# A change to a kernel

A Trainium2 kernel in raw Bass. Each change is traced through the code before it is run; then its result is given, and at the end why.

## The inputs

From the reference program:

~~~python
kernel_name = 'mk_metaformer_d4_conv_nhwc128_r4_2532b5'
~~~

The reference program's inputs, by name, type and shape:

~~~text
x: float32 [1, 128, 128, 32]
L0_conv_ln_in_w: float32 [32]
L0_conv_ln_in_b: float32 [32]
L0_conv_Wga: float32 [32, 32]
L0_conv_bga: float32 [32]
L0_conv_Wla: float32 [32, 32]
L0_conv_bla: float32 [32]
L0_conv_Wgb: float32 [32, 32]
L0_conv_bgb: float32 [32]
L0_conv_Wlb: float32 [32, 32]
L0_conv_blb: float32 [32]
L0_conv_ln_o_w: float32 [32]
L0_conv_ln_o_b: float32 [32]
L0_conv_Wgo: float32 [32, 32]
L0_conv_bgo: float32 [32]
L0_conv_Wlo: float32 [32, 32]
L0_conv_blo: float32 [32]
L0_ffn_gate_w: float32 [16, 32]
L0_ffn_gate_b: float32 [16]
L0_ffn_weight1: float32 [16, 33, 128]
L0_ffn_weight2: float32 [16, 129, 32]
L1_conv_mask: float32 [1, 128, 128]
L1_conv_w_ap: float32 [32, 32]
L1_conv_b_ap: float32 [32]
L1_conv_w_ag: float32 [32, 32]
L1_conv_b_ag: float32 [32]
L1_conv_w_bp: float32 [32, 32]
L1_conv_b_bp: float32 [32]
L1_conv_w_bg: float32 [32, 32]
L1_conv_b_bg: float32 [32]
L1_conv_w_g: float32 [32, 32]
L1_conv_b_g: float32 [32]
L1_conv_w_z: float32 [32, 32]
L1_conv_b_z: float32 [32]
L1_conv_ln_in_w: float32 [32]
L1_conv_ln_in_b: float32 [32]
L1_conv_ln_out_w: float32 [32]
L1_conv_ln_out_b: float32 [32]
L1_ffn_W: float32 [32, 32]
L1_ffn_V: float32 [32, 32]
L1_ffn_gamma: float32 [32]
L1_ffn_beta: float32 [32]
L2_conv_W: float32 [9, 32, 32]
L2_ffn_W: float32 [32, 32]
L2_ffn_V: float32 [32, 32]
L2_ffn_gamma: float32 [32]
L2_ffn_beta: float32 [32]
L3_conv_norm_g: float32 [32]
L3_conv_norm_b: float32 [32]
L3_conv_w1: float32 [32, 64]
L3_conv_b1: float32 [64]
L3_conv_w2: float32 [32, 64]
L3_conv_b2: float32 [64]
L3_conv_wg: float32 [32, 32]
L3_conv_bg: float32 [32]
L3_conv_onorm_g: float32 [32]
L3_conv_onorm_b: float32 [32]
L3_conv_wo: float32 [32, 32]
L3_conv_bo: float32 [32]
L3_ffn_router_w: float32 [32, 8]
L3_ffn_router_b: float32 [8]
L3_ffn_expert_w: float32 [8, 32, 32]
L3_ffn_expert_b: float32 [8, 32]
~~~

## The kernel

This version passes the check below. Parts that the changes do not touch are left out, as marked.

~~~python
from contextlib import ExitStack
import concourse.bass as bass
from concourse import mybir
from concourse.alu_op_type import AluOpType as ALU
F32 = mybir.dt.float32
I32 = mybir.dt.int32
BF16 = mybir.dt.bfloat16
ACT = mybir.ActivationFunctionType
AX = mybir.AxisListType
N = 128
C = 32
G, S = 4, 32
NC = N * C
GC = G * C
BANK = 512
Q = 8
LAG = 2
LOADS = 4
SQ = S // Q
# ... lines 20 to 22 left out
SEGT = SEGI * N
E3 = 8
SLOTS = 4
# ... lines 26 to 32 stand in the diff
NCH = NC // CHUNK
# ... lines 34 to 47 stand in the diff
SCAN_COPIES = 36
FAR = 1.0e30
FIXED_TOL = 2.0 ** -22
# ... lines 51 to 53 left out
for _name, _count in (
    [(f"{l}_w", 160) for l in ("L0", "L1", "L3")] + [(f"{l}_wo", 32) for l in ("L0", "L1", "L3")]
    + [(f"{l}_{v}", 1) for l in ("L0", "L1", "L3") for v in ("lnw", "lnb", "low", "lob")]
    + [("gate", E0), ("gate_b", 1), ("conv", TAPS * C)]
    + [(f"{l}_{v}", n) for l in ("R1", "R2") for v, n in (("W", C), ("VT", C), ("gamma", 1), ("beta", 1))]
# ... lines 59 to 69 left out
NROW = _at
class Stage:
    def __init__(self, name, src, dst, scratch, eps, e2):
        self.name, self.s, self.at = name, {}, {}
        self.src, self.dst, self.scratch = src, dst, scratch
        self.eps, self.e2 = eps, e2
# ... lines 76 to 79 left out
        self.wbank = self.wcol = 0
def build(nc, x_d, par_d, row_d, mask_d, w1_d, w2_d, w2l_d, out_d):
    with ExitStack() as ctx:
        def sb(name, shape, dt=F32):
            return ctx.enter_context(nc.sbuf_tensor(name, shape, dt))
        def sem(name):
            return ctx.enter_context(nc.semaphore(name))
        XR = sb("x_rows", [N, NC])
        XC = sb("x_cols", [N, NC])
# ... lines 89 to 91 left out
        AB = sb("ab", [N, 2 * NC])
        BT = ZT
        GATE = sb("gate", [N, NC])
        SIG = sb("sig", [N, SLOTS, 2 * GC])
        TMP = sb("tmp", [N, 2, 2 * BANK])
        par = sb("par", [GC, NPAR])
        row = sb("row", [1, NROW])
        mask = sb("mask", [N, N])
        stats = sb("stats", [N, 4, N])
        moments = sb("moments", [N, Q, SQ * G, 3])
        ident = sb("ident", [N, N])
# ... lines 103 to 108 left out
        cent = sb("cent", [GC, GC])
        same32 = sb("same32", [N, G, C])
        same16 = sb("same16", [N, SEG, E0])
# ... lines 112 to 117 stand in the diff
        bo = {l: sb(f"bo_{l}", [N, C]) for l in TRIS}
        scaled = {l: sb(f"scaled_{l}", [GC, 5 * C]) for l in TRIS}
        wotmp = {l: sb(f"wotmp_{l}", [GC, GC + C]) for l in TRIS}
# ... lines 121 to 126 left out
        def bank(b, cols=BANK, n=1):
            return PSUM[:, b * BANK:b * BANK + (n - 1) * BANK + cols]
        def blocks(t):
            return t[:, 0:NC].rearrange("p (g s c) -> p g s c", g=G, s=S)
        def pcol(name, rows=GC):
            a, n = PAR[name]
            return par[0:rows, a:a + n]
        def prow(name):
            a, n = ROW[name]
            return row[0:1, a:a + n]
# ... lines 137 to 141 left out
        const_pool = sem("const_pool")
        const_dve = sem("const_dve")
        const_act = sem("const_act")
        X_LOADED = [[(x_in[q * LOADS // Q], 16 * G)] for q in range(Q)]
        families = {
            "norm": "moments:8 std:8 rstd:8 centred:8 z:8",
            "scale": "moments:8 std:8 rstd:8 z:8",
            "turn": "zt_ps:8 zt:8",
            "weights": "w_half:4 w_dve:4 w_pe:1",
            "ones": "one:8",
# ... lines 152 to 158 stand in the diff
        def stage(name, kinds, own="", src=None, dst=None, scratch=None, eps=0, e2=0.0):
            L = Stage(name, src, dst, scratch, eps, e2)
            for kind in kinds.split():
                if kind not in shared:
                    shared[kind] = [0, {}]
                    for word in families[kind].split():
                        shared[kind][1][word.split(":")[0]] = sem(f"{kind}_{word.split(':')[0]}")
                before, sems = shared[kind]
                shared[kind][0] += 1
                for word in families[kind].split():
                    key, n = word.split(":")
                    L.s[key], L.at[key] = sems[key], before * int(n)
            for key in own.split():
                L.s[key], L.at[key] = sem(f"{name}_{key}"), 0
# ... lines 173 to 176 left out
        t0 = stage("L0", "norm weights ones tri", "bt_ps bt_act bt_dve", src=XC, scratch=XR, eps=0, e2=EPS)
        f0 = stage("F0", "scale turn", "w_gate w_dve lg_ps lg_act pad best top neg cand_ps cand fin mk_ps mk sel exp esum tot_ps tot w wt_ps"
                   " wt_act wt_dve pool_ps pl plt_ps plt h_ps h o_ps outm_ps outm y_ps done", src=XC, eps=1, e2=0.0)
        t1 = stage("L1", "norm weights ones tri", src=XC, scratch=XR, eps=0, e2=EPS)
        r1 = stage("R1", "scale turn rec", "g_ps g_y0 g_y1 g_edge_ps g_edge g_turned", src=XC, eps=1, e2=0.0)
# ... lines 182 to 185 left out
        r2 = stage("R2", "scale turn rec", "g_ps g_y0 g_y1 g_edge_ps g_edge g_turned", src=XC, eps=1, e2=0.0)
        t3 = stage("L3", "norm weights ones tri", src=XC, scratch=XR, eps=0, e2=EPS)
        f3 = stage("F3", "norm ones turn", "w_dve w_pe rank hot rt_ps top diff sg e_ps e_mul e_half e_last e_quart e_sum done", src=XC, eps=1, e2=0.0)
# ... lines 189 to 191 left out
        t0.ready = X_LOADED
        f0.ready = x_chunks(t0)
        t1.ready = [[(f0.s["done"], min(2 * (q % 4) + 2 + SEGI * (q // 4), SEGI // 2))] for q in range(Q)]
        r1.ready = x_chunks(t1)
# ... lines 196 to 198 left out
        r2.ready = [turned(v2)] * Q
        t3.ready = x_chunks(r2)
        f3.ready = x_chunks(t3)
        for L in (t0, t1, t3, f3):
            L.function = ACT.Sigmoid
        f0.function = ACT.Exp
        f0.outputs_of, r1.outputs_of = t0, t1
        t3.banks_free = x_done(r2)
        f3.early_banks_free = [(t3.s["o_mul"], t3.at["o_mul"] + S // 4 - 2)]
        f3.banks_free = [(t3.s["o_mul"], t3.at["o_mul"] + S // 4)]
# ... lines 209 to 219 left out
        def ln_dve_step(dve, L, u):
            X4 = by_block(L.src) if L is sc else blocks(L.src).rearrange("p g s c -> p s g c")
            Z4 = by_block(Z)
            STD, RSTD = ln_parts()
            q, before = u, u - 1
# ... lines 225 to 242 left out
        def ln_act_step(act, L, u):
            STD, _ = ln_parts()
# ... lines 245 to 260 left out
        def ln_pool_step(pool, L, u):
            q = u - 1
            if 0 <= q < Q:
# ... lines 264 to 272 left out
                _, RSTD = ln_parts()
# ... lines 274 to 287 left out
        def warm_table(act, function):
            k = warmed[0]
            warmed[0] += 1
            if k == 0:
                act.wait_ge(const_pool, POOL_CONSTS)
            act.activation(warm_out[:, k:k + 1], onesf[0:1, 0:1], function)
        def turn_pe(pe, L, b, src, ps="zt_ps", act="zt_act", dve="zt_dve"):
# ... lines 295 to 299 left out
        def turn_copy(eng, L, b, dst, done, ps="zt_ps"):
# ... lines 301 to 312 left out
        def turn_z_pe(pe, L, b):
# ... lines 314 to 318 left out
            for k in range(4):
                m = pe.transpose(bank(b % 2)[:, k * N:(k + 1) * N], block_of(Z)(4 * b + k), ident[:, :])
# ... lines 321 to 324 left out
        def consts_pool(pool):
            pool.memset(ident[:, :], 0.0).then_inc(const_pool, 1)
            pool.wait_ge(const_pool, 1)
            pool.affine_select(out=ident[:, :], in_=ident[:, :], compare_op=ALU.not_equal, fill=1.0, base=0,
                               pattern=[[-1, N]], channel_multiplier=1).then_inc(const_pool, 1)
            pool.memset(shift[:, :], 0.0).then_inc(const_pool, 1)
            pool.wait_ge(const_pool, 3)
            pool.affine_select(out=shift[:, :], in_=shift[:, :], compare_op=ALU.not_equal, fill=1.0, base=C,
                               pattern=[[-1, N]], channel_multiplier=1).then_inc(const_pool, 1)
            for k, v in enumerate((EPS_C * EPS, EPS, EPS_C)):
                pool.memset(eps[:, k:k + 1], v).then_inc(const_pool, 1)
            pool.memset(onesf[:, :], 1.0).then_inc(const_pool, 1)
# ... lines 337 to 342 stand in the diff
            dve.tensor_reduce(d32[:, :], i3.rearrange("p (g c) -> p c g", g=G), AX.X, ALU.add).then_inc(const_dve, 1)
            dve.tensor_reduce(m4[:, :], i3.rearrange("p (g c) -> p g c", g=G), AX.X, ALU.add).then_inc(const_dve, 1)
            dve.tensor_reduce(d16[:, :], i3.rearrange("p (s e) -> p e s", e=E0), AX.X, ALU.add).then_inc(const_dve, 1)
            dve.tensor_reduce(m8[:, :], i3.rearrange("p (s e) -> p s e", e=E0), AX.X, ALU.add).then_inc(const_dve, 1)
            dve.wait_ge(const_dve, 4)
            g_c = [N, G, C]
            dve.tensor_scalar(cent[:, :].rearrange("p (g c) -> p g c", g=G), m4[:, :].unsqueeze(2).to_broadcast(g_c),
                              -1.0 / C, None, ALU.mult).then_inc(const_dve, 1)
            dve.wait_ge(const_dve, 5)
            dve.tensor_tensor(cent[:, :], cent[:, :], ident[:, :], ALU.add).then_inc(const_dve, 1)
            dve.tensor_scalar(same32[:, :, :], d32[:, :].unsqueeze(1).to_broadcast(g_c), 1.0 / G, None, ALU.mult)\
                .then_inc(const_dve, 1)
            dve.tensor_copy(same16[:, :, :], d16[:, :].unsqueeze(1).to_broadcast([N, SEG, E0])).then_inc(const_dve, 1)
            dve.tensor_copy(e16[:, :, :], d16[0:E0, :].unsqueeze(1).to_broadcast([E0, SEG, E0])).then_inc(const_dve, 1)
            dve.tensor_scalar(fold[:, :].rearrange("p (g c) -> p g c", g=G), m4[:, :].unsqueeze(2).to_broadcast(g_c),
                              d32[:, C - 1:C], -1.0, ALU.mult, ALU.mult).then_inc(const_dve, 1)
            dve.wait_ge(const_dve, 10)
            dve.tensor_tensor(fold[:, :], fold[:, :], ident[:, :], ALU.add).then_inc(const_dve, 1)
            dve.tensor_tensor(m2[:, :], m4[:, 0:2], m4[:, 2:4], ALU.add).then_inc(const_dve, 1)
# ... lines 362 to 370 left out
        TRI_W = 4
        def tri_weights1_dve(dve, L):
            l, sm = L.name, L.s["w_half"]
            dve.tensor_scalar(scaled[l][:, :], pcol(f"{l}_w"), pcol(f"{l}_lnw"), None, ALU.mult).then_inc(sm, 1)
            dve.tensor_scalar(wotmp[l][:, GC:], pcol(f"{l}_wo"), pcol(f"{l}_low"), None, ALU.mult).then_inc(sm, 1)
            dve.tensor_scalar(lnb_at[l][:, :], last[:, :, :].rearrange("p g c -> p (g c)"), pcol(f"{l}_lnb", C), None,
                              ALU.mult).then_inc(sm, 1)
            dve.wait_ge(sm, L.at["w_half"] + 2)
            dve.tensor_tensor(wotmp[l][:, 0:GC].rearrange("p (g c) -> p g c", g=G),
                              wotmp[l][:, GC:].unsqueeze(1).to_broadcast([GC, G, C]),
                              m4[:, :].unsqueeze(2).to_broadcast([GC, G, C]), ALU.mult).then_inc(sm, 1)
        def tri_weights2_dve(dve, L):
            l, sm = L.name, L.s["w_dve"]
            dve.wait_ge(L.s["w_pe"], L.at["w_pe"] + 1)
            dve.wait_ge(const_dve, DVE_CONSTS)
            dve.tensor_tensor(wp[l][:, :, :], bank(L.wbank)[:, 0:5 * C].unsqueeze(1).to_broadcast([GC, 2, 5 * C]),
                              m2[:, :].unsqueeze(2).to_broadcast([GC, 2, 5 * C]), ALU.mult).then_inc(sm, 1)
            dve.tensor_copy(bo[l][:, :], bank(L.wbank)[:, 160:192]).then_inc(sm, 1)
# ... lines 389 to 482 left out
        def tri_act(act, L, after):
# ... lines 484 to 501 left out
            def out_deviation(b):
                act.wait_ge(L.s["o_sum"], L.at["o_sum"] + b + 1)
                act.activation(stats[:, 0, 16 * b:16 * b + 16], stats[:, 2, 16 * b:16 * b + 16], ACT.Sqrt,
                               bias=eps[:, 1:2], scale=1.0 / C).then_inc(L.s["o_std"], 1)
# ... lines 506 to 649 left out
        def f0_pe(pe):
# ... lines 651 to 704 left out
            for e in range(E0):
                m = pe.matmul(bank(6)[0:C, 320 + e:321 + e], w2[:, e, :], hid[:, 1, e:e + 1], start=True, stop=True)
            m.then_inc(L.s["o_ps"], 1)
# ... lines 708 to 714 stand in the diff
                    pe.wait_ge(L.s["done"], L.at["done"] + b - 3)
                for k in range(2):
                    i = 2 * b + k
# ... lines 718 to 720 left out
        def f0_act(act):
            L = f0
            for b in range(4):
                act.wait_ge(L.s["lg_ps"], L.at["lg_ps"] + b + 1)
                act.activation(LOG[:, b * BANK:(b + 1) * BANK], bank(AS_FREED[b]), ACT.Identity, bias=pcol("gate_b"))\
                    .then_inc(L.s["lg_act"], 1)
            act.wait_ge(L.s["neg"], L.at["neg"] + 1)
            act.activation(PROB, LOG[:, 0:SEGT], ACT.Exp, bias=small[:, 0:1], accum_out=small[:, 1:2])\
# ... lines 729 to 743 left out
        def f0_dve(dve):
# ... lines 745 to 803 left out
            dve.tensor_reduce(pool32[:, :], PM.rearrange("p s c -> p c s"), AX.X, ALU.add).then_inc(L.s["pl"], 1)
            dve.wait_ge(L.s["pl"], L.at["pl"] + 2)
            dve.tensor_reduce(small[:, 7:8], pool32[:, :], AX.X, ALU.add).then_inc(L.s["pl"], 1)
# ... lines 807 to 812 left out
            dve.tensor_tensor(o2[:, :, :], bank(6)[0:C, 320:320 + E0].unsqueeze(1).to_broadcast([C, SEG, E0]),
                              w2l[:, :].unsqueeze(1).to_broadcast([C, SEG, E0]), ALU.add).then_inc(L.s["plt"], 1)
# ... lines 815 to 819 left out
            for b in range(SEGI // 2):
                dve.wait_ge(L.s["y_ps"], L.at["y_ps"] + b + 1)
                for k in range(2):
                    x = xi[:, 2 * b + k]
                    i = dve.tensor_tensor(x, x, bank(2 + b % 4)[:, k * SEG * C:(k + 1) * SEG * C]
                                          .rearrange("p (s c) -> p s c", s=SEG), ALU.add)
                i.then_inc(L.s["done"], 1)
                if b % 2:
                    ln_dve_step(dve, t1, b // 2)
            for u in range(SEGI // 4, LN_STEPS):
                ln_dve_step(dve, t1, u)
        Y = AB[:, 0:(N + 1) * S].rearrange("p (n s) -> p n s", s=S)
        inner = Y[:, CHUNK:N:CHUNK, :]
        old = sb("old", [GC, NCH_N - 1, S])
        moved = sb("moved", [GC, NCH_N, S])
        bns = sb("bns", [GC, 8, 6])
# ... lines 836 to 848 stand in the diff
            groups = m4[:, :].unsqueeze(2).to_broadcast(g_c)
            dve.tensor_reduce(w_cent[:, 0:1], w, AX.X, ALU.add).then_inc(L.s["w_sum"], 1)
            dve.tensor_tensor(W["vt"][:, :].rearrange("p (g c) -> p g c", g=G),
                              pcol(f"{L.name}_VT").unsqueeze(1).to_broadcast(g_c), groups, ALU.mult).then_inc(L.s["w_half"], 1)
# ... lines 853 to 874 stand in the diff
            def turn_y(b):
# ... lines 876 to 882 stand in the diff
                if b < 0:
                    continue
                wait_output_read(pe, L, b)
                pe.wait_ge(L.s["zt"], L.at["zt"] + b + 1)
                if b >= 6:
                    pe.wait_ge(L.s["wx"], L.at["wx"] + b - 5)
                pe.matmul(bank(AS_FREED[b % 6]), W["wraw"][:, :], ZTIME[:, :, 4 * b:4 * b + 4], start=True, stop=True)\
                    .then_inc(L.s["wx_ps"], 1)
# ... lines 891 to 916 stand in the diff
            pe.wait_ge(L.s["chk"], L.at["chk"] + 4)
            pe.transpose(bank(1)[0:1, 0:GC], mv[:, 10:11], ident[:, :]).then_inc(L.s["chk_ps"], 1)
            turn_y(2).then_inc(L.s["y_ps"], 1)
# ... lines 920 to 922 left out
            with pe.If(differs != 0):
                with pe.Fori(0, GENERAL_ROUNDS) as r:
                    for h in range(STREAMS):
                        pe.wait_ge(L.s[f"g_y{h}"], r * CHUNK + (L.at[f"g_y{h}"] + 1))
                    pe.matmul(bank(4, 1), shift[:, :], Y[:, N, S - 1:], start=True, stop=True)\
                        .then_inc(L.s["g_edge_ps"], 1)
                    with pe.Fori(0, CHUNK // 2) as pair:
                        for k in range(2):
                            for h in range(STREAMS):
                                if k == h == 0:
                                    pe.wait_ge(L.s["g_edge"], r * 2 + (L.at["g_edge"] + 2))
                                _, recur = rec_step(pe, L, pair * 2 + k, k, h)
                                pe.wait_ge(L.s[f"g_y{h}"], r * CHUNK + pair * 2 + (L.at[f"g_y{h}"] + k + 1))
                                recur().then_inc(L.s["g_ps"], 1)
                for h in range(STREAMS):
                    pe.wait_ge(L.s[f"g_y{h}"], L.at[f"g_y{h}"] + GENERAL_ROUNDS * CHUNK + 1)
                for b in range(4):
                    m = turn_y(b)
                m.then_inc(L.s["g_turned"], 1)
            for b in range(4, S // 4):
# ... lines 943 to 961 stand in the diff
                with act.Fori(0, GENERAL_ROUNDS) as r:
                    with act.Fori(0, CHUNK // 2) as pair:
                        for k in range(2):
                            for h in range(STREAMS):
# ... lines 966 to 975 stand in the diff
            dve.wait_ge(L.s["flag"], L.at["flag"] + 1)
            dve.tensor_scalar(flag_i[:, :], flag_f[:, :], bound, None, ALU.is_gt).then_inc(L.s["flag"], 1)
        def rec_dve(dve, L, after):
            W = rec_w[L.name]
            for b in range(8):
                dve.wait_ge(L.s["wx_ps"], L.at["wx_ps"] + b + 1)
                dve.bn_stats(bns[:, b, :], bank(AS_FREED[b % 6])).then_inc(L.s["wx"], 1)
            dve.wait_ge(L.s["wx"], L.at["wx"] + 8)
            dve.bn_aggr(mv[:, 0:2], bns[:, :, :].rearrange("p b k -> p (b k)")).then_inc(L.s["bn"], 1)
            dve.wait_ge(L.s["bn_ps"], L.at["bn_ps"] + 1)
# ... lines 986 to 1013 stand in the diff
            dve.wait_ge(L.s["edge_ps"], L.at["edge_ps"] + 2)
            dve.tensor_tensor(moved[:, 0, 0:1], bank(0, 1), Y[:, 0, 0:1], ALU.subtract).then_inc(L.s["chk"], 1)
            dve.wait_ge(L.s["chk"], L.at["chk"] + 3)
            dve.tensor_reduce(mv[:, 10:11], moved[:, :, :].rearrange("p b s -> p (b s)"), AX.X, ALU.max,
                              apply_absolute_value=True).then_inc(L.s["chk"], 1)
            set_flag(dve, L, bank(1)[0:1, 0:GC], FIXED_TOL)
            for h in range(STREAMS):
# ... lines 1021 to 1023 left out
            with dve.If(differs != 0):
                with dve.Fori(0, GENERAL_ROUNDS) as r:
                    dve.wait_ge(L.s["g_edge_ps"], L.at["g_edge_ps"] + r + 1)
                    dve.tensor_copy(Y[:, 0, 0:1], bank(4, 1)).then_inc(L.s["g_edge"], 1)
                    dve.tensor_copy(Y[:, 0, 1:], Y[:, N, 0:S - 1]).then_inc(L.s["g_edge"], 1)
# ... lines 1029 to 1038 left out
        NB = N // G
        ROWB = NB + 2
        RIN = GATE[:, :].rearrange("p (i n) -> p i n", i=N)
        SCN = AB[:, 0:(N + 1) * ROWB].rearrange("p (i n) -> p i n", n=ROWB)
        ends = SCN[:, 0:N:CHUNK, 1:1 + NB]
        kept = TMP[:, 0, 0:ROWCH * NB].rearrange("p (k n) -> p k n", n=NB)
        differ = TMP[:, 1, 0:ROWCH * NB]
        toep = sb("toep", [GC, 3, G, C])
        def scan_weights_pool(pool):
            pool.memset(toep[:, :, :, :], 0.0).then_inc(sc.s["w_dve"], 1)
            pool.wait_ge(sc.s["w_dve"], sc.at["w_dve"] + 1)
            pool.wait_ge(par_first, PAR_FIRST)
            a = PAR["conv"][0]
            for m in range(G):
                for b in range(3):
                    for mo in range(G):
                        tap = TAPS // 2 + G * (b - 1) + m - mo
                        if 0 <= tap < TAPS:
                            pool.tensor_copy(toep[m * C:(m + 1) * C, b, mo, :],
# ... lines 1058 to 1065 stand in the diff
            pool.memset(SCN[:, 0, :], 0.0).then_inc(L.s["pads"], 1)
# ... lines 1067 to 1073 stand in the diff
            turn_all_z_pe(pe, L)
            pe.wait_ge(L.s["pads"], L.at["pads"] + 2)
            pe.wait_ge(L.s["w_pool"], L.at["w_pool"] + SCAN_COPIES)
            def turn_rows(b):
# ... lines 1078 to 1097 stand in the diff
            turn_rows(1).then_inc(L.s["y_ps"], 1)
            pe.wait_ge(L.s["size"], L.at["size"] + 2)
            pe.matmul(bank(1)[0:1, 0:GC], mv[:, 11:12], ident[:, :], start=True, stop=False)
            pe.wait_ge(L.s["chk"], L.at["chk"] + 2)
            pe.matmul(bank(1)[0:1, 0:GC], mv[:, 10:11], ident[:, :], start=False, stop=True).then_inc(L.s["chk_ps"], 1)
# ... lines 1103 to 1106 left out
            with pe.If(differs != 0):
                with pe.Fori(0, GENERAL_SCANS) as r:
                    with pe.Fori(0, CHUNK // 2) as pair:
                        for k in range(2):
                            for h in range(STREAMS):
                                if k == h == 0:
                                    pe.wait_ge(L.s["g_row1"], r * CHUNK + (L.at["g_row1"] + 1))
                                pe.wait_ge(L.s[f"g_row{h}"], r * CHUNK + pair * 2 + (L.at[f"g_row{h}"] + k + 1))
                                step(pair * 2 + k, h).then_inc(L.s["g_conv"], 1)
                for h in range(STREAMS):
                    pe.wait_ge(L.s[f"g_row{h}"], L.at[f"g_row{h}"] + GENERAL_SCANS * CHUNK + 1)
# ... lines 1118 to 1120 left out
            for b in range(4, NB // 4):
                pe.wait_ge(L.s["done"], L.at["done"] + b - 3)
                turn_rows(b).then_inc(L.s["y_ps"], 1)
# ... lines 1124 to 1150 stand in the diff
            dve.wait_ge(L.s["row1"], L.at["row1"] + STEPS + 1)
            dve.tensor_tensor(differ.rearrange("p (k n) -> p k n", n=NB), kept, ends, ALU.subtract)\
                .then_inc(L.s["chk"], 1)
            dve.wait_ge(L.s["chk"], L.at["chk"] + 1)
            dve.tensor_reduce(mv[:, 10:11], differ, AX.X, ALU.max, apply_absolute_value=True).then_inc(L.s["chk"], 1)
            set_flag(dve, L, bank(1)[0:1, 0:GC], 0.0)
            for h in range(STREAMS):
# ... lines 1158 to 1160 left out
            with dve.If(differs != 0):
                with dve.Fori(0, GENERAL_SCANS) as r:
                    with dve.Fori(0, CHUNK // 2) as pair:
                        for k in range(2):
                            for h in range(STREAMS):
                                dve.wait_ge(L.s["g_conv"], r * (2 * CHUNK) + pair * 4 + (L.at["g_conv"] + 2 * k + h + 1))
                                row_step(pair * 2 + k, h).then_inc(L.s[f"g_row{h}"], 1)
                dve.wait_ge(L.s["g_turned"], L.at["g_turned"] + 1)
            for b in range(NB // 4):
                dve.wait_ge(L.s["y_ps"], L.at["y_ps"] + b + 1)
                x = XR[:, b * BANK:(b + 1) * BANK]
                dve.tensor_tensor(x, x, bank(4 + b % 4), ALU.add).then_inc(L.s["done"], 1)
# ... lines 1173 to 1193 left out
        def f3_weights_pool(pool):
            for e in range(E3):
                pool.memset(rank[:, e:e + 1], float(E3 - e)).then_inc(f3.s["rank"], 1)
# ... lines 1197 to 1268 left out
        def f3_dve(dve):
# ... lines 1270 to 1297 left out
            def weigh(s):
# ... lines 1299 to 1301 left out
                dve.tensor_tensor(WEIGHED[:, s % 4, :].rearrange("p (e g c) -> p e g c", e=E3, g=G), f3_out(s),
                                  wts[:, s].unsqueeze(3).to_broadcast([N, E3, G, C]), ALU.mult).then_inc(L.s["e_mul"], 1)
            def add_pair(j):
                dve.wait_ge(L.s["e_sum"], L.at["e_sum"] + j + 1)
                dve.tensor_tensor(pair_x(j), pair_x(j), bank(6 + j % 2, 2 * GC).rearrange("p (s g c) -> p s g c", s=2, g=G),
                                  ALU.add).then_inc(L.s["done"], 1)
# ... lines 1308 to 1320 left out
        def half_sum(eng, s, done="e_half"):
            halves = WEIGHED[:, s % 4, :].rearrange("p (a e f) -> p a e f", a=2, f=GC)
            eng.tensor_tensor(HALVES[:, s // 2 % 4, :, s % 2, :], halves[:, 0], halves[:, 1], ALU.add)\
                .then_inc(f3.s[done], 1)
        def quarter_sum(eng, j, done="e_quart"):
            halves = HALVES[:, j % 4, :, 1, :]
            eng.tensor_tensor(halves[:, 0:2], halves[:, 0:2], halves[:, 2:4], ALU.add).then_inc(f3.s[done], 1)
        def f3_pool(pool):
            L = f3
            pool.wait_ge(L.s["sg"], L.at["sg"] + 1)
            pool.tensor_tensor(RT[5], RT[1], W1S.unsqueeze(2).to_broadcast([N, N, E3]), ALU.mult).then_inc(L.s["hot"], 1)
            for s in range(S - 1):
                pool.wait_ge(L.s["e_mul"], L.at["e_mul"] + s + 1)
                if s >= 8:
                    pool.wait_ge(L.s["e_sum"], L.at["e_sum"] + s // 2 - 3)
                half_sum(pool, s)
# ... lines 1337 to 1344 stand in the diff
            rec_weights_pe(pe, r1)
            rec_weights_pe(pe, r2)
        def later_weights_dve(dve):
            tri_weights2_dve(dve, t1)
            tri_weights2_dve(dve, t3)
            f3_weights_dve(dve)
            rec_weights2_dve(dve, r1)
            rec_weights2_dve(dve, r2)
        block = ctx.enter_context(nc.Block())
        @block.sync
        def _(sp):
            XC4, D4 = blocks(XC), x_d.rearrange("(g s) j c -> j g s c", g=G)
            for q in range(LOADS):
                if q == 1:
                    sp.dma_start(par[:, :], par_d).then_inc(par_first, 16)
                    sp.dma_start(row[:, :], row_d).then_inc(par_first, 16)
# ... lines 1361 to 1368 left out
            for b in range(S // 4):
                sp.wait_ge(f3.s["done"], f3.at["done"] + 2 * b + 2)
# ... lines 1371 to 1374 left out
        def _(pool):
            consts_pool(pool)
            f3_weights_pool(pool)
            ln_pool(pool, t0)
            scan_weights_pool(pool)
            tri_pool(pool, t0, f0)
# ... lines 1381 to 1391 stand in the diff
        @block.scalar
        def _(act):
            ln_act(act, t0)
            tri_act(act, t0, f0)
            f0_act(act)
            ln_act(act, t1)
            tri_act(act, t1, r1)
            rec_act(act, r1)
# ... lines 1400 to 1402 left out
            ln_act(act, r2)
            rec_act(act, r2)
            ln_act(act, t3)
            tri_act(act, t3, f3)
            f3_act(act)
        @block.vector
        def _(dve):
# ... lines 1410 to 1430 left out
        def _(pe):
# ... lines 1432 to 1443 left out
def packed(inputs, np):
    def col(a, rows=N):
# ... lines 1446 to 1468 left out
    row = np.concatenate([np.asarray(r) for r in rows])[None, :]
# ... lines 1470 to 1492 left out
~~~

## The check

Each version is built for the chip and then run in the instruction-level simulator with its race detector on. The run must end, and the outputs must be finite and agree with the reference within bounds. A version can fail by a data race, a semaphore race, a deadlock, NaN or inf, wrong values, a read of memory that it has not written, or a refusal by the build. The simulator fills memory that was never written with NaN and refuses most reads of bytes that still belong to an earlier tile. The race detector takes semaphore waits and drains, with what follows from them, as order. Queue order serves between TensorE's matmuls and transposes, except in the row-tile case below; on another engine it does not order a compute instruction's write after an earlier compute instruction's read, whatever the distance. It also counts as data races, when nothing orders them, two engines on one PSUM bank and 32-partition quadrant, reads included; two matmuls from different row tiles of one tiling mode into one bank and quadrant; and two Pool instructions in which different Q7 cores both read or both write the same 16 partitions, the cores being counted from each operand's start partition. A wait on an engine's compute instruction covers its earlier compute instructions. Most reads of SBUF or PSUM bytes last written under another tensor's name are refused, padding included.

## Change 1, to the kernel above

~~~diff
--- before.py
+++ after.py
@@ -26,7 +26,7 @@
 HALF_ROWS = G * C // 2
 TAPS = 9
 CHUNK = 16
-WARM = 12
+WARM = 11
 ROUNDS = ((CHUNK - WARM, WARM, 0), (0, CHUNK, WARM))
 STEPS = WARM + CHUNK
 STREAMS = 2
@@ -34,14 +34,14 @@
 NS = NCH // STREAMS
 NCH_N = N // CHUNK
 NS_N = NCH_N // STREAMS
-STREAM_ORDER = ((0, 1), (1, 0))
+REC_ORDER = (1, 0)
 ROWCH = N // CHUNK
 ROWS_S = ROWCH // STREAMS
 GENERAL_ROUNDS = G * NCH - 1
 GENERAL_SCANS = ROWCH - 1
 EPS, EPS_C = 1e-5, 1e-6
 TRIS = ("L0", "L1", "L3")
-POOL_CONSTS = 11
+POOL_CONSTS = 12
 DVE_CONSTS = 12
 PAR_FIRST = 16 * 2
 PAR_LOADS = 16 * 4
@@ -112,6 +112,7 @@
         shift = sb("shift", [N, N])
         eps = sb("eps", [N, 4])
         onesf = sb("onesf", [1, N])
+        half = sb("half", [N, 1])
         warm_out = sb("warm_out", [1, 32])
         wp = {l: sb(f"wp_{l}", [GC, 2, 5 * C]) for l in TRIS}
         wo = {l: sb(f"wo_{l}", [GC, 2, GC]) for l in TRIS}
@@ -152,7 +153,8 @@
             "tri": "zt_ps:8 zt:8 proj:32 sig:32 gate:32 lin:32 k_ps:8 k_act:4 k_dve:4 kt_ps:8 kt:8"
                    " o_ps:8 o_sq:8 o_sum:8 o_std:8 o_rstd:8 o_rg:8 o_mul:8 xg:8 xb:8 done:8",
             "turn_x": "ps:8 act:4 dve:4",
-            "rec": "w_sum:1 w_cent:1 w_half:2 w_dve:1 w_pe:1 wx_ps:8 wx:8 bn:4 bnc:2 bn_ps:3 std1:1 bnw:5 step_ps:56 step_y0:29 step_y1:29 edge_ps:2"
+            "rec": "w_sum:1 w_cent:1 w_half:3 w_dve:3 w_pe:1 wx_ps:8 wx:8 bn:3 bnc:1 bn_ps:3 std1:1 bnw:3 bias:2 step_ps:54 step_y0:27"
+                   " step_y1:27 edge_ps:2"
                    " edge:3 chk:4 chk_ps:1 flag:2 y_ps:8 done:8",
         }
         shared = {}
@@ -337,6 +339,7 @@
             pool.memset(last[:, :, 0:C - 1], 0.0).then_inc(const_pool, 1)
             pool.memset(last[:, :, C - 1:], 1.0).then_inc(const_pool, 1)
             pool.memset(gw[:, :, :], 0.0).then_inc(const_pool, 1)
+            pool.memset(half[:, :], 0.5).then_inc(const_pool, 1)
         def consts_dve(dve):
             dve.wait_ge(const_pool, POOL_CONSTS)
             i3 = ident[:, :]
@@ -708,7 +711,7 @@
             pe.wait_ge(L.s["plt"], L.at["plt"] + 2)
             pe.matmul(bank(6)[:, 352:352 + C], o2[:, :, :], ident[0:C, 0:C], start=True, stop=True).then_inc(L.s["outm_ps"], 1)
             pe.wait_ge(L.s["outm"], L.at["outm"] + 1)
-            for V, count in ((t1, TRI_W), (t3, TRI_W), (f3, 2), (r1, 1), (r2, 1)):
+            for V, count in ((t1, TRI_W), (t3, TRI_W), (f3, 2), (r1, 3), (r2, 3)):
                 pe.wait_ge(V.s["w_dve"], V.at["w_dve"] + count)
             for b in range(SEGI // 2):
                 if b >= 4:
@@ -836,13 +839,12 @@
         mv = sb("mv", [GC, 12])
         flag_f = sb("flag_f", [1, 1])
         flag_i = sb("flag_i", [1, 1], I32)
-        wbn = sb("wbn", [GC, GC])
         wbnt = sb("wbnt", [GC, GC])
         w_cent = sb("w_cent", [GC, C + 1])
         rec_w = {}
         for L in (r1, r2):
-            rec_w[L.name] = {k: sb(f"{L.name}_{k}", [GC, GC]) for k in ("wbd", "wraw", "vt")}
-            rec_w[L.name] |= {"wbn": wbn, "wbnt": wbnt}
+            rec_w[L.name] = {k: sb(f"{L.name}_{k}", [GC, GC]) for k in ("wraw", "wgam", "vt")}
+            rec_w[L.name] |= {"wbd": sb(f"{L.name}_wbd", [GC, 2 * GC]), "beta0": sb(f"{L.name}_beta0", [GC, 1]), "wbnt": wbnt}
         def rec_weights1_dve(dve, L):
             W, w = rec_w[L.name], pcol(f"{L.name}_W")
             g_c = [GC, G, C]
@@ -853,22 +855,32 @@
             dve.wait_ge(L.s["w_sum"], L.at["w_sum"] + 1)
             dve.tensor_scalar(w_cent[:, 1:], w, float(C), w_cent[:, 0:1], ALU.mult, ALU.subtract).then_inc(L.s["w_cent"], 1)
             dve.wait_ge(L.s["w_cent"], L.at["w_cent"] + 1)
-            dve.scalar_tensor_tensor(out=W["wbd"][:, :].rearrange("p (g c) -> p g c", g=G),
+            dve.scalar_tensor_tensor(out=W["wbd"][:, 0:GC].rearrange("p (g c) -> p g c", g=G),
                                      in0=w_cent[:, 1:].unsqueeze(1).to_broadcast(g_c), scalar=1.0 / C, in1=groups,
                                      op0=ALU.mult, op1=ALU.mult).then_inc(L.s["w_half"], 1)
+            dve.wait_ge(L.s["w_half"], L.at["w_half"] + 2)
+            dve.tensor_scalar(W["wbd"][:, GC:], W["wbd"][:, 0:GC], pcol(f"{L.name}_gamma"), None, ALU.mult)\
+                .then_inc(L.s["w_half"], 1)
         def rec_weights2_dve(dve, L):
             dve.wait_ge(L.s["w_pe"], L.at["w_pe"] + 1)
-            dve.tensor_copy(rec_w[L.name]["wraw"][:, :], bank(L.wbank)[:, L.wcol:L.wcol + GC]).then_inc(L.s["w_dve"], 1)
+            W, o = rec_w[L.name], bank(L.wbank)[:, L.wcol:]
+            dve.tensor_copy(W["wraw"][:, :], o[:, 0:GC]).then_inc(L.s["w_dve"], 1)
+            dve.tensor_copy(W["wgam"][:, :], o[:, GC:2 * GC]).then_inc(L.s["w_dve"], 1)
+            dve.tensor_tensor(W["beta0"][:, :], pcol(f"{L.name}_beta"), bank(L.wbank + 1)[:, L.vcol:L.vcol + 1], ALU.add)\
+                .then_inc(L.s["w_dve"], 1)
         def rec_weights_pe(pe, L):
-            pe.wait_ge(L.s["w_half"], L.at["w_half"] + 2)
-            pe.transpose(bank(L.wbank)[:, L.wcol:L.wcol + GC], rec_w[L.name]["wbd"][:, :], ident[:, :])\
+            W, o = rec_w[L.name], bank(L.wbank)[:, L.wcol:]
+            pe.wait_ge(L.s["w_half"], L.at["w_half"] + 3)
+            for k in range(2):
+                pe.transpose(o[:, k * GC:(k + 1) * GC], W["wbd"][:, k * GC:(k + 1) * GC], ident[:, :])
+            pe.matmul(bank(L.wbank + 1)[:, L.vcol:L.vcol + 1], W["vt"][:, :], half[:, :], start=True, stop=True)\
                 .then_inc(L.s["w_pe"], 1)
         ZTIME = ZT[:, :, :].rearrange("p s f -> p (s f)").rearrange("p (n s) -> p n s", s=S)
         def chunks(t, off, h):
             return t[:, bass.ds(off + h * NS_N * CHUNK, NS_N, CHUNK), :]
-        def rec_step(pe, L, off, k, h):
+        def rec_step(pe, L, off, k, h, alone=False):
             W, o = rec_w[L.name], bank(2 * h + k, NS)
-            return (pe.matmul(o, W["wbnt"][:, :], chunks(ZTIME, off, h), start=True, stop=False),
+            return (pe.matmul(o, W["wbnt"][:, :], chunks(ZTIME, off, h), start=True, stop=alone),
                     lambda: pe.matmul(o, W["vt"][:, :], chunks(Y, off, h), start=False, stop=True))
         def rec_pe(pe, L):
             W = rec_w[L.name]
@@ -876,7 +888,7 @@
                 for s in range(4 * b, 4 * b + 4):
                     m = pe.transpose(bank(4 + b % 4)[:, s % 4 * N:(s % 4 + 1) * N], Y[:, 1:, s], ident[:, :])
                 return m
-            pe.wait_ge(L.s["w_dve"], L.at["w_dve"] + 1)
+            pe.wait_ge(L.s["w_dve"], L.at["w_dve"] + 3)
             for b in range(-1, 8):
                 if b < 7:
                     turn_z_pe(pe, L, b + 1)
@@ -891,26 +903,34 @@
             same = same32[:, :, :]
             pe.wait_ge(L.s["bn"], L.at["bn"] + 1)
             pe.matmul(bank(6)[:, 0:1], same, mv[:, 0:1], start=True, stop=True).then_inc(L.s["bn_ps"], 1)
-            pe.wait_ge(L.s["bn"], L.at["bn"] + 4)
+            pe.wait_ge(L.s["bn"], L.at["bn"] + 3)
             pe.matmul(bank(7)[:, 0:1], same, mv[:, 4:5], start=True, stop=True).then_inc(L.s["bn_ps"], 1)
-            pe.wait_ge(L.s["bnw"], L.at["bnw"] + 4)
-            pe.transpose(bank(6)[:, 0:GC], W["wbn"][:, :], ident[:, :]).then_inc(L.s["bn_ps"], 1)
-            pe.wait_ge(L.s["bnw"], L.at["bnw"] + 5)
-            for r, (first, steps, before) in enumerate(ROUNDS):
-                for k in range(steps):
-                    for n, h in enumerate(STREAM_ORDER[r]):
-                        _, recur = rec_step(pe, L, first + k, k % 2, h)
-                        if r == 1 and k == n == 0:
-                            for each in range(STREAMS):
-                                pe.wait_ge(L.s[f"step_y{each}"], L.at[f"step_y{each}"] + before + 1)
-                            pe.matmul(bank(4, 1), shift[:, :], Y[:, N, S - 1:], start=True, stop=True)\
-                                .then_inc(L.s["edge_ps"], 1)
-                        if r == 1 and k == 0 and h == 0:
-                            pe.wait_ge(L.s["edge"], L.at["edge"] + 2)
-                        pe.wait_ge(L.s[f"step_y{h}"], L.at[f"step_y{h}"] + before + k + 1)
+            pe.wait_ge(L.s["bnw"], L.at["bnw"] + 1)
+            pe.matmul(bank(7)[:, GC:2 * GC], mv[:, 7:8].to_broadcast([GC, GC]), ident[:, :], start=True, stop=True)\
+                .then_inc(L.s["bn_ps"], 1)
+            pe.wait_ge(L.s["bnw"], L.at["bnw"] + 3)
+            for k in range(WARM):
+                for h in REC_ORDER:
+                    given, recur = rec_step(pe, L, CHUNK - WARM + k, k % 2, h, alone=k == 0)
+                    if k == 0:
+                        given.then_inc(L.s["step_ps"], 1)
+                    else:
+                        pe.wait_ge(L.s[f"step_y{h}"], L.at[f"step_y{h}"] + k)
                         recur().then_inc(L.s["step_ps"], 1)
+            begins = {h: rec_step(pe, L, 0, WARM % 2, h)[1] for h in REC_ORDER}
+            pe.wait_ge(L.s["step_y1"], L.at["step_y1"] + WARM)
+            pe.matmul(bank(4, 1), shift[:, :], Y[:, N, S - 1:], start=True, stop=True).then_inc(L.s["edge_ps"], 1)
+            pe.wait_ge(L.s["step_y0"], L.at["step_y0"] + WARM)
+            begins[1]().then_inc(L.s["step_ps"], 1)
+            pe.wait_ge(L.s["edge"], L.at["edge"] + 2)
+            begins[0]().then_inc(L.s["step_ps"], 1)
+            for k in range(1, CHUNK):
+                for h in REC_ORDER:
+                    _, recur = rec_step(pe, L, k, (WARM + k) % 2, h)
+                    pe.wait_ge(L.s[f"step_y{h}"], L.at[f"step_y{h}"] + WARM + k)
+                    recur().then_inc(L.s["step_ps"], 1)
             for h in range(STREAMS):
-                pe.wait_ge(L.s[f"step_y{h}"], L.at[f"step_y{h}"] + STEPS + 1)
+                pe.wait_ge(L.s[f"step_y{h}"], L.at[f"step_y{h}"] + STEPS)
             pe.matmul(bank(0, 1), shift[:, :], Y[:, N, S - 1:], start=True, stop=True).then_inc(L.s["edge_ps"], 1)
             turn_y(0).then_inc(L.s["y_ps"], 1)
             turn_y(1).then_inc(L.s["y_ps"], 1)
@@ -943,19 +963,19 @@
                 pe.wait_ge(L.s["done"], L.at["done"] + b - 3)
                 turn_y(b).then_inc(L.s["y_ps"], 1)
         def rec_act(act, L):
-            act.wait_ge(L.s["bnc"], L.at["bnc"] + 1)
-            act.activation(mv[:, 6:7], mv[:, 5:6], ACT.Sqrt, bias=eps[:, 1:2]).then_inc(L.s["std1"], 1)
+            act.wait_ge(L.s["bn_ps"], L.at["bn_ps"] + 2)
+            act.activation(mv[:, 6:7], bank(7, 1), ACT.Sqrt, bias=eps[:, 1:2]).then_inc(L.s["std1"], 1)
             warm_table(act, ACT.Sigmoid)
-            act.wait_ge(L.s["bnw"], L.at["bnw"] + 3)
+            act.wait_ge(L.s["bias"], L.at["bias"] + 2)
             bias = mv[:, 9:10]
-            for r, (first, steps, before) in enumerate(ROUNDS):
+            for first, steps, before in ROUNDS:
                 for k in range(steps):
-                    for n, h in enumerate(STREAM_ORDER[r]):
+                    for n, h in enumerate(REC_ORDER):
                         act.wait_ge(L.s["step_ps"], L.at["step_ps"] + 2 * (before + k) + n + 1)
-                        if r == 1 and k == steps - 1 and n == 0:
+                        if before and k == steps - 1 and n == 0:
                             act.wait_ge(L.s["edge"], L.at["edge"] + 3)
-                        act.activation(chunks(Y, first + k + 1, h), bank(2 * h + k % 2, NS), ACT.Sigmoid,
-                                       bias=bias).then_inc(L.s[f"step_y{h}"], 1)
+                        act.activation(chunks(Y, first + k + 1, h), bank(2 * h + (before + k) % 2, NS), ACT.Sigmoid,
+                                       bias=bias if before + k else mv[:, 3:4]).then_inc(L.s[f"step_y{h}"], 1)
             act.wait_ge(L.s["flag"], L.at["flag"] + 2)
             differs = act.value_load(flag_i[0:1, 0:1], min_val=0, max_val=1)
             with act.If(differs != 0):
@@ -966,10 +986,6 @@
                                 act.wait_ge(L.s["g_ps"], r * (2 * CHUNK) + pair * 4 + (L.at["g_ps"] + 2 * k + h + 1))
                                 act.activation(chunks(Y, pair * 2 + (k + 1), h), bank(2 * h + k, NS), ACT.Sigmoid,
                                                bias=bias).then_inc(L.s[f"g_y{h}"], 1)
-        def rec_pool(pool, L):
-            pool.wait_ge(L.s["z"], L.at["z"] + Q)
-            for h in range(STREAMS):
-                pool.memset(chunks(Y, CHUNK - WARM, h), 0.0).then_inc(L.s[f"step_y{h}"], 1)
         def set_flag(dve, L, differences, bound):
             dve.wait_ge(L.s["chk_ps"], L.at["chk_ps"] + 1)
             dve.tensor_reduce(flag_f[:, :], differences, AX.X, ALU.max).then_inc(L.s["flag"], 1)
@@ -986,28 +1002,25 @@
             dve.wait_ge(L.s["bn"], L.at["bn"] + 1)
             dve.tensor_tensor(mv[:, 2:3], mv[:, 0:1], bank(6, 1), ALU.subtract).then_inc(L.s["bn"], 1)
             dve.wait_ge(L.s["bn"], L.at["bn"] + 2)
-            dve.tensor_tensor(mv[:, 3:4], mv[:, 2:3], mv[:, 2:3], ALU.mult).then_inc(L.s["bn"], 1)
-            dve.wait_ge(L.s["bn"], L.at["bn"] + 3)
-            dve.tensor_tensor(mv[:, 4:5], mv[:, 3:4], mv[:, 1:2], ALU.add).then_inc(L.s["bn"], 1)
-            dve.wait_ge(L.s["bn_ps"], L.at["bn_ps"] + 2)
-            dve.tensor_copy(mv[:, 5:6], bank(7, 1)).then_inc(L.s["bnc"], 1)
+            dve.scalar_tensor_tensor(out=mv[:, 4:5], in0=mv[:, 2:3], scalar=mv[:, 2:3], in1=mv[:, 1:2], op0=ALU.mult,
+                                     op1=ALU.add).then_inc(L.s["bn"], 1)
             dve.wait_ge(L.s["std1"], L.at["std1"] + 1)
             dve.reciprocal(mv[:, 7:8], mv[:, 6:7]).then_inc(L.s["bnw"], 1)
             dve.wait_ge(L.s["bnw"], L.at["bnw"] + 1)
             dve.tensor_tensor(mv[:, 8:9], mv[:, 7:8], pcol(f"{L.name}_gamma"), ALU.mult).then_inc(L.s["bnw"], 1)
             dve.wait_ge(L.s["bnw"], L.at["bnw"] + 2)
             dve.tensor_tensor(mv[:, 11:12], bank(6, 1), mv[:, 8:9], ALU.mult).then_inc(L.s["bnc"], 1)
-            dve.wait_ge(L.s["bnc"], L.at["bnc"] + 2)
-            dve.tensor_tensor(mv[:, 9:10], pcol(f"{L.name}_beta"), mv[:, 11:12], ALU.subtract).then_inc(L.s["bnw"], 1)
-            dve.tensor_scalar(W["wbn"][:, :], W["wbd"][:, :], mv[:, 8:9], None, ALU.mult).then_inc(L.s["bnw"], 1)
             dve.wait_ge(L.s["bn_ps"], L.at["bn_ps"] + 3)
-            dve.tensor_copy(W["wbnt"][:, :], bank(6, GC)).then_inc(L.s["bnw"], 1)
+            dve.tensor_tensor(W["wbnt"][:, :], W["wgam"][:, :], bank(7)[:, GC:2 * GC], ALU.mult).then_inc(L.s["bnw"], 1)
+            dve.wait_ge(L.s["bnc"], L.at["bnc"] + 1)
+            dve.tensor_tensor(mv[:, 3:4], W["beta0"][:, :], mv[:, 11:12], ALU.subtract).then_inc(L.s["bias"], 1)
+            dve.tensor_tensor(mv[:, 9:10], pcol(f"{L.name}_beta"), mv[:, 11:12], ALU.subtract).then_inc(L.s["bias"], 1)
             dve.wait_ge(L.s["edge_ps"], L.at["edge_ps"] + 1)
             dve.tensor_copy(Y[:, 0, 0:1], bank(4, 1)).then_inc(L.s["edge"], 1)
             dve.tensor_copy(Y[:, 0, 1:], Y[:, N, 0:S - 1]).then_inc(L.s["edge"], 1)
             dve.tensor_copy(old[:, :, :], inner).then_inc(L.s["edge"], 1)
             for h in range(STREAMS):
-                dve.wait_ge(L.s[f"step_y{h}"], L.at[f"step_y{h}"] + STEPS + 1)
+                dve.wait_ge(L.s[f"step_y{h}"], L.at[f"step_y{h}"] + STEPS)
             dve.wait_ge(L.s["edge"], L.at["edge"] + 3)
             dve.tensor_tensor(moved[:, 1:, :], inner, old[:, :, :], ALU.subtract).then_inc(L.s["chk"], 1)
             dve.tensor_tensor(moved[:, 0, 1:], Y[:, N, 0:S - 1], Y[:, 0, 1:], ALU.subtract).then_inc(L.s["chk"], 1)
@@ -1058,8 +1071,8 @@
                                              par[m * C:(m + 1) * C, a + tap * C:a + (tap + 1) * C])\
                                 .then_inc(sc.s["w_pool"], 1)
             pool.wait_ge(sc.s["w_pool"], SCAN_COPIES)
-        def scan_rows(t, off, h):
-            return t[:, bass.ds(off + h * ROWS_S * CHUNK, ROWS_S, CHUNK), :]
+        def scan_rows(t, off, h, count=ROWS_S):
+            return t[:, bass.ds(off + h * ROWS_S * CHUNK, count, CHUNK), :]
         def scan_pool(pool):
             L = sc
             pool.wait_ge(L.s["z"], L.at["z"] + Q)
@@ -1067,7 +1080,8 @@
             pool.memset(SCN[:, 1:, 0:ROWB:ROWB - 1], 0.0).then_inc(L.s["pads"], 1)
             pool.wait_ge(L.s["zt"], L.at["zt"] + NB // 4)
             for h in range(STREAMS):
-                pool.tensor_copy(scan_rows(SCN[:, :, 1:1 + NB], CHUNK - WARM, h), scan_rows(RIN, CHUNK - WARM - 1, h))\
+                pool.tensor_copy(scan_rows(SCN[:, :, 1:1 + NB], CHUNK - WARM, h, ROWS_S - h),
+                                 scan_rows(RIN, CHUNK - WARM - 1, h, ROWS_S - h))\
                     .then_inc(L.s[f"row{h}"], 1)
         def scan_pe(pe):
             L = sc
@@ -1078,20 +1092,18 @@
                 for n in range(4 * b, 4 * b + 4):
                     m = pe.transpose(bank(4 + b % 4)[:, n % 4 * N:(n % 4 + 1) * N], SCN[:, 1:, 1 + n], ident[:, :])
                 return m
-            def step(off, h):
+            def step(off, h, count=ROWS_S):
                 for b in range(3):
-                    m = pe.matmul(bank(2 + h, ROWS_S * NB), toep[:, b, :, :], scan_rows(SCN[:, :, b:b + NB], off, h),
+                    m = pe.matmul(bank(2 + h, count * NB), toep[:, b, :, :], scan_rows(SCN[:, :, b:b + NB], off, h, count),
                                   start=(b == 0), stop=(b == 2))
                 return m
-            for r, (first, steps, before) in enumerate(ROUNDS):
-                if r >= 1:
-                    for h in range(STREAMS):
-                        pe.wait_ge(L.s[f"row{h}"], L.at[f"row{h}"] + before + 1)
-                    pe.wait_ge(L.s["kept"], L.at["kept"] + 1)
+            for first, steps, before in ROUNDS:
                 for k in range(steps):
                     for h in range(STREAMS):
+                        if before and k == 0 and h == 1:
+                            pe.wait_ge(L.s["row0"], L.at["row0"] + WARM + 1)
                         pe.wait_ge(L.s[f"row{h}"], L.at[f"row{h}"] + before + k + 1)
-                        step(first + k, h).then_inc(L.s["conv"], 1)
+                        step(first + k, h, ROWS_S if before else ROWS_S - h).then_inc(L.s["conv"], 1)
             for h in range(STREAMS):
                 pe.wait_ge(L.s[f"row{h}"], L.at[f"row{h}"] + STEPS + 1)
             turn_rows(0).then_inc(L.s["y_ps"], 1)
@@ -1124,27 +1136,27 @@
         def scan_dve(dve):
             L = sc
             dve.wait_ge(L.s["zt"], L.at["zt"] + NB // 4)
-            def row_step(off, h):
+            def row_step(off, h, count=ROWS_S):
                 return dve.scalar_tensor_tensor(
-                    out=scan_rows(SCN[:, :, 1:1 + NB], off + 1, h),
-                    in0=bank(2 + h, ROWS_S * NB).rearrange("p (k n) -> p k n", n=NB), scalar=0.0,
-                    in1=scan_rows(RIN, off, h), op0=ALU.max, op1=ALU.add)
+                    out=scan_rows(SCN[:, :, 1:1 + NB], off + 1, h, count),
+                    in0=bank(2 + h, count * NB).rearrange("p (k n) -> p k n", n=NB), scalar=0.0,
+                    in1=scan_rows(RIN, off, h, count), op0=ALU.max, op1=ALU.add)
             for h in range(STREAMS):
                 dve.wait_ge(L.s[f"row{h}"], L.at[f"row{h}"] + 1)
-            for r, (first, steps, before) in enumerate(ROUNDS):
-                if r >= 1:
-                    dve.wait_ge(L.s["row0"], L.at["row0"] + before + 1)
-                    dve.wait_ge(L.s["row1"], L.at["row1"] + before + 1)
-                    dve.tensor_copy(kept, ends).then_inc(L.s["kept"], 1)
-                    dve.wait_ge(L.s["kept"], L.at["kept"] + 1)
+            for first, steps, before in ROUNDS:
                 for k in range(steps):
                     for h in range(STREAMS):
                         dve.wait_ge(L.s["conv"], L.at["conv"] + 2 * (before + k) + h + 1)
-                        row_step(first + k, h).then_inc(L.s[f"row{h}"], 1)
-                    if r == 1 and k == 1:
+                        row_step(first + k, h, ROWS_S if before else ROWS_S - h).then_inc(L.s[f"row{h}"], 1)
+                    if before and k == 0:
+                        dve.wait_ge(L.s["row0"], L.at["row0"] + WARM + 1)
+                        dve.wait_ge(L.s["row1"], L.at["row1"] + WARM + 1)
+                        dve.tensor_copy(kept, ends).then_inc(L.s["kept"], 1)
+                    if before and k == 1:
+                        dve.wait_ge(L.s["kept"], L.at["kept"] + 1)
                         dve.tensor_reduce(mv[:, 11:12], kept.rearrange("p k n -> p (k n)"), AX.X, ALU.max,
                                           apply_absolute_value=True).then_inc(L.s["size"], 1)
-                    if r == 1 and k == 2:
+                    if before and k == 2:
                         dve.wait_ge(L.s["size"], L.at["size"] + 1)
                         dve.tensor_scalar(mv[:, 11:12], mv[:, 11:12], -SCAN_TOL, None, ALU.mult).then_inc(L.s["size"], 1)
             dve.wait_ge(L.s["row0"], L.at["row0"] + STEPS + 1)
@@ -1337,8 +1349,9 @@
                 if s % 2:
                     pool.wait_ge(L.s["e_half"], L.at["e_half"] + s + 1)
                     quarter_sum(pool, s // 2)
-        for L, b, col in ((t0, 2, 0), (t1, 0, 0), (t3, 1, 0), (f3, 4, 0), (r1, 5, 0), (r2, 5, GC)):
+        for L, b, col in ((t0, 2, 0), (t1, 0, 0), (t3, 1, 0), (f3, 4, 0), (r1, 5, 0), (r2, 5, 2 * GC)):
             L.wbank, L.wcol = b, col
+        r1.vcol, r2.vcol = 400, 401
         def later_weights_pe(pe):
             tri_weights_pe(pe, t3)
             f3_weights_pe(pe)
@@ -1381,11 +1394,9 @@
             f0_pool(pool)
             ln_pool(pool, t1)
             tri_pool(pool, t1, r1)
-            rec_pool(pool, r1)
             ln_pool(pool, sc)
             scan_pool(pool)
             ln_pool(pool, r2)
-            rec_pool(pool, r2)
             ln_pool(pool, t3)
             tri_pool(pool, t3, f3)
             f3_pool(pool)
~~~

### Trace

1. Hunks in order.
- Constants: `WARM` 12 to 11 (so `STEPS` 27), `STREAM_ORDER` becomes `REC_ORDER = (1, 0)`, `POOL_CONSTS` 12.
- New tensor `half` [N,1] and its memset; the "rec" counts change and `bias:2` is new.
- `f0_pe` waits 3 instead of 1 on the r1/r2 `w_dve`.
- `wbn` is removed; `wgam`, a doubled `wbd` and `beta0` are new.
- Weight builders: a second transpose into the `wbank`, and a matmul into `wbank + 1` at column 400 or 401.
- `rec_pe`: banks 6 and 7 for statistics, a broadcast matmul, the warm loop, the edge matmul in bank 4, the main loop.
- `rec_act`: Sqrt straight from bank 7, a wait on `bias`, a different bias at step 0.
- `rec_pool` is removed, with its two calls.
- `rec_dve`: shorter statistics chain, and the bias pair.
- Scan: stream 1 warms 3 rows, `kept` is copied later, waits move.
- `wcol`/`vcol` values.

2. Constants. Does the extra memset agree with 12? The constant was 11 and one increment is added, so `wait_ge(const_pool, POOL_CONSTS)` still means all of them. `half` has 4 bytes per partition and is written by Pool under its own name. Its PE reader waits on `w_half`, DVE work that follows `consts_dve`'s wait if placed after it; the placement lines are left out.

3. Counts. `w_half`: vt 1, `wbd` left 2, gamma half 3, matching `w_half:3`; PE waits for 3. `w_dve`: wraw, wgam, beta0, 3. `bn`: aggr, subtract, scalar_tensor_tensor, 3. `bnw`: reciprocal, gamma, wbnt, 3. `bias`: 2. `step_ps`: 11·2 + 2 + 15·2 = 54. `step_y`: 27 each without Pool's increment. All agree with the family string.

4. Weights. The columns in bank 5 are 0..255 for r1 and 256..511 for r2: exactly 512. The small matmul goes to bank 6, column 400 or 401, outside the printed 320..383 uses. Whether PE's r2 writes to banks 5 and 6 are ordered against DVE's r1 reads depends on where `later_weights_dve` stands, which is left out; this stays open.

5. BN chain. `mv[:, 7:8].to_broadcast([GC, GC])` against `ident` gives out[m,n] = rstd[n], which scales the columns of `wgam` as `wbnt` needs. Does the write to `bank(7)[:, GC:2 * GC]` collide with ACT's read of `bank(7, 1)`? ACT's Sqrt raises `std1`, DVE waits for it before reciprocal, and PE waits for `bnw` 1: ordered. DVE's read of bank 6 comes before wbnt, and PE waits `bnw` 3 before its steps. No cycle: PE needs `bnw` 3, DVE needs `bn_ps` 3, PE's third needs only `bnw` 1.

6. Warm loop, step 0. Without Pool's memset, does anything read unwritten Y? At k = 0 only `given` is issued, with `alone` true, so Y is not read. ACT uses `mv[:, 3:4]` = beta0 − mean term, beta0 holding vt.T·0.5: a start state of 0.5. ACT waits `bias` 2, so both biases are written. Step 1 waits `step_y` 1 and reads Y rows 6, 22, and so on, just written.

7. Bank reuse by the `given` matmuls. Step k = 2 rewrites bank 2h, read by ACT at k = 0; PE waited `step_y` ≥ 1 at k = 1. At k = 10 PE has waited 10 for both streams, so `begins` may write banks 1 and 3 (`WARM % 2` = 1), last read at k = 9. Main k = 1 uses banks 0 and 2 after waits of 11 on both. Main k = 15 (total 26) uses banks 0 and 2, last read at total 24; PE waited 25 at k = 14. This closes.

8. The edge. The printed order is `pe.wait_ge(L.s["step_y1"], L.at["step_y1"] + WARM)`, then the bank 4 matmul with `.then_inc(L.s["edge_ps"], 1)`, and only then `pe.wait_ge(L.s["step_y0"], L.at["step_y0"] + WARM)`. The removed code waited for each stream before that matmul. Row N = 128 is the last of stream 1's 80, 96, 112, 128, so the matmul's own read is covered. What else relies on `edge_ps` 1?

9. DVE waits `edge_ps` + 1 and runs three copies: Y row 0 from bank 4, Y row 0 from row N, and `dve.tensor_copy(old[:, :, :], inner)`. `inner` is `Y[:, CHUNK:N:CHUNK, :]`: rows 16, 32, 48, 64, 80, 96, 112. Who wrote them last? At warm k = 10, `chunks(Y, 5 + 10 + 1, h)`: stream 0 writes 16, 32, 48, 64 and stream 1 writes 80 to 128. ACT follows `REC_ORDER`, so h = 1 comes first and then h = 0. The increment of `step_y1` to 11 therefore precedes the stream 0 write on ACT's queue.

10. Is stream 0's write ordered before that copy by another route? A wait on `step_y1` 11 covers ACT's earlier instructions, not the next one. PE's `recur` for h = 0, k = 10 was issued earlier and permits the ACT write but does not wait for its end. PE's `step_y0` wait comes after the `edge_ps` increment, so it does not reach DVE. DVE's own `step_y{h}` waits, for `STEPS`, come after the `old` copy, and none stands among the three copies. The Trainium skill's overview page says engines run in parallel and meet only through semaphores. So ACT's write of rows 16, 32, 48, 64 and DVE's read of the same bytes are unordered. ACT's `edge` + 3 wait guards only the later overwrite at main k = 15.

11. Scan. Warm stream 1 takes rows 69, 85, 101 and ends at 80, 96, 112; row 64 comes from stream 0. Main h = 1, k = 0 waits `row0` ≥ 12, closing that read. `kept` reads rows 0..112 after both rows reach 12; they are rewritten only at k = 15, on DVE itself, past the `kept` wait. Nothing further found here.

12. Forecast. Counts, step 0 and bank reuse hold. The fault is the `old` copy released by stream 1 alone: the missing order exists on every schedule, so the detector should report an ACT/DVE race on Y in r1. Deadlock and wrong final values have no support. A possible bank conflict in the weights would fall under the same letter.

Verdict before the run: it fails with a data race (chance of passing: 4 in 100).

### Result

The version failed with a data race.

~~~text
RaceCondition: Single-core race (core 0)
READ(ab) without proper synchronization with prior op WRITE(ab) which is Activation instruction #293, but this READ is only synchronized with Activation instructions through #292.
Prior Instruction I-1282 : ACT Activation wait:S[rec_step_ps]>=22 out=[dt.float32@ab_set+512:[[8192, 128], [512, 4], [1, 32]]] in=[dt.float32@psum_set:[[4096, 128], [1, 128]], dt.float32@mv_set+9:[[12, 128], [1, 1]], 1, 0] func=ActivationFunctionType.Sigmoid  update:S[rec_step_y0]++1
Current Instruction I-2914 : DVE TensorCopy out=[dt.float32@old_set:[[224, 128], [1, 224]]] in=[dt.float32@ab_set+512:[[8192, 128], [512, 7], [1, 32]]]  update:S[rec_edge]++1
~~~

## Trying a fix

Steps 8 to 10 found it. Activation #293 (I-1282, `rec_step_ps` >= 22) is stream 0's k = 10 Sigmoid; DVE is synchronized through #292, stream 1's. I-2914 is the `old` copy into `old_set`. Only that copy needs stream 0, so a DVE wait there spares the early edge matmul.

~~~diff
--- before.py
+++ after.py
@@ -1019,4 +1019,5 @@
             dve.tensor_copy(Y[:, 0, 0:1], bank(4, 1)).then_inc(L.s["edge"], 1)
             dve.tensor_copy(Y[:, 0, 1:], Y[:, N, 0:S - 1]).then_inc(L.s["edge"], 1)
+            dve.wait_ge(L.s["step_y0"], L.at["step_y0"] + WARM)
             dve.tensor_copy(old[:, :, :], inner).then_inc(L.s["edge"], 1)
             for h in range(STREAMS):
~~~

Count 11 of `step_y0` is the increment of I-1282, so the wait covers its write. Rows from stream 1 stay covered through `edge_ps`. The warm steps need nothing from these DVE copies, so no cycle arises, and ACT's later increments follow the counted ones in order. No count changes. The remaining risk is a second fault in the rest of r1, the reshaped scan or r2, which the stopped run may not have reached; the traced waits there hold. Chance of passing: 88 in 100.

The patched version passed the check.

The patched version passed, which confirms the missing order on stream 0; it was not run on a chip. The wait cures the fault: it holds back only the `old` copy and what follows it on DVE, while the edge matmul and the two row 0 copies still follow stream 1 alone. Moving PE's `step_y0` wait back above the edge matmul would also do, but would give up that early start.

## Why change 1 failed

The deciding rule, that engines run in parallel and are ordered only through semaphores, is the Trainium skill's. Before the change, PE waited for both streams ahead of the edge matmul, so DVE's single wait on `edge_ps` carried both streams' writes to the `old` copy. A chip is exposed to the moved wait too: a copy that ran early could put stale rows in `old` and falsify the convergence check.

The trace in hindsight. The forecast before the first run was right, and steps 8 to 10 decided it. Recounted: `step_ps` 22 + 2 + 30 = 54, each `step_y` 11 + 16 = 27, `bnw` 3, `bias` 2. Step 4's doubt about banks 5 and 6 rested on the left-out call order; the patched version's pass shows that the checker finds no race there. Step 2's placement of the weight builders also rested on left-out lines, and the pass bears it out. The same pass supports the closings of steps 5 to 7 and 11 in the simulator.

To carry over. When a wait is moved below an instruction whose increment other engines use, list every read and write released by that increment, and check that each earlier access the wait used to cover is still ordered before it where the two touch the same bytes or the same PSUM bank and quadrant, or are another pair that the race detector counts as a race, by a wait of its own or by another route.
